# A change to a kernel

A Trainium2 kernel in Tile for eight cores. Each change is traced through the code before it is run; then its result is given, and at the end why.

## The inputs

From the reference program:

~~~python
kernel_name = 'mk_decoder_preln_d1_seqx_r4_0e44dd'
~~~

The reference program's inputs, by name, type and shape, before any split over the cores:

~~~text
x: bfloat16 [4, 512, 256]
ctx_768: bfloat16 [4, 512, 192]
L0_attn_Wq: bfloat16 [256, 256]
L0_attn_Wk: bfloat16 [256, 256]
L0_attn_Wv: bfloat16 [256, 256]
L0_attn_Wo: bfloat16 [256, 256]
L0_attn_bo: bfloat16 [256]
L0_xattn_Wq: bfloat16 [256, 256]
L0_xattn_bq: bfloat16 [256]
L0_xattn_Wkv: bfloat16 [192, 512]
L0_xattn_bkv: bfloat16 [512]
L0_xattn_Wo: bfloat16 [256, 256]
L0_xattn_bo: bfloat16 [256]
L0_ffn_gate_weight: bfloat16 [8, 256]
L0_ffn_ln_gamma: bfloat16 [256]
L0_ffn_ln_beta: bfloat16 [256]
L0_ffn_wi: bfloat16 [8, 256, 1024]
L0_ffn_wo: bfloat16 [8, 1024, 256]
L0_ffn_conf_w1: bfloat16 [128, 256]
L0_ffn_conf_b1: bfloat16 [128]
L0_ffn_conf_w2: bfloat16 [1, 128]
L0_ffn_conf_b2: bfloat16 [1]
L0_ffn_comp_w: bfloat16 [1, 256]
L0_ffn_comp_b: bfloat16 [1]
~~~

## The kernel

This version passes the check below. Parts that the changes do not touch are left out, as marked.

~~~python
import numpy as np
import ml_dtypes
import concourse.bass as bass
import concourse.tile as tile
from concourse import mybir
BF = mybir.dt.bfloat16
F32 = mybir.dt.float32
F16 = mybir.dt.float16
I32 = mybir.dt.int32
U32 = mybir.dt.uint32
ALU = mybir.AluOpType
ACTF = mybir.ActivationFunctionType
AX = mybir.AxisListType
NH = 16
EPS = 1e-5
NB = 11
ALLC = [list(range(8))]
def input_shard_spec():
    return {
        "x": (("core_a", "core_b"), None, None),
        "ctx_768": (("core_a", "core_b"), None, None),
    }
def host_tables():
# ... lines 24 to 54 left out
    e8 = np.tile(np.arange(8)[None, :], (128, 1))
    tc0 = np.concatenate(
        [np.eye(128), tri, np.ones((128, 128)), mh, 8.0 - e8, np.tile(np.arange(160)[None, :], (128, 1))], axis=1
# ... lines 58 to 65 left out
def kernel(tc, ins, outs):
# ... lines 67 to 78 left out
    ):
        cache = {}
        marks = {}
        def t(name, shape, dt=BF):
            if name not in cache:
                cache[name] = sb.tile(shape, dt, name=name)
            return cache[name]
        def psc(shape=(128, 1024), dt=F32):
            return ps.tile(list(shape), dt, name="sc", tag="sc")
        def pm(shape, dt=F32):
            return ps.tile(shape, dt, name="m", tag="m")
        def po(shape, dt=F32):
            return ps.tile(shape, dt, name="o", tag="o")
# ... lines 92 to 96 left out
        c0 = t("c0", [128, 560])
# ... lines 98 to 102 left out
        ident, tri, ones = c0[:, 0:128], c0[:, 128:256], c0[:, 256:384]
# ... lines 104 to 118 left out
        cx = t("cx", [128, 4, 256])
# ... lines 120 to 161 left out
        V = t("V", [128, 4, NH, 17])
# ... lines 163 to 167 left out
        mhf = t("mhf", [128, 8], F32)
        def swap_weights(i, cp_):
            s4 = wqkv[:, i].rearrange("p k (a two) -> p k a two", two=2)
            d4 = wsw[:, i].rearrange("p k (a two) -> p k a two", two=2)
            cp_(d4[:, :, :, 0], s4[:, :, :, 1])
            cp_(d4[:, :, :, 1], s4[:, :, :, 0])
        def mask8(eng, dst, src, hs=range(8)):
            h0, h1 = hs[0], hs[-1] + 1
            if eng == "v":
                n = h1 - h0
                nc.vector.tensor_tensor(
                    out=dst[:, h0:h1],
                    in0=src[:, None, :].to_broadcast([128, n, 128]),
                    in1=mh[:, h0:h1, None].to_broadcast([128, n, 128]),
                    op=ALU.mult,
                )
                return
            for h in hs:
                if eng == "s":
                    nc.scalar.activation(dst[:, h], src, ACTF.Copy, scale=mhf[:, h : h + 1])
                else:
                    nc.gpsimd.tensor_scalar(
                        out=dst[:, h], in0=src, scalar1=mhf[:, h : h + 1], scalar2=1.0, op0=ALU.mult, op1=ALU.mult
                    )
        xnT = t("xnT", [128, 2, 4, 2, 64])
        QTm = t("QTm", [128, 2, 2, 8, 128])
        Q2m = t("Q2m", [128, 2, 2, 8, 128])
        KT = t("KT", [128, 2, 512])
        K2T = t("K2T", [128, 2, 512])
        xq = t("xq", [128, 2, 2, 128])
        xn = t("xn", [128, 2, 2, 256])
        qr = t("qr", [128, 2, 2, 128])
        def rsqrt(o, v, eps=EPS):
            if eps:
                nc.gpsimd.tensor_scalar(out=o, in0=v, scalar1=eps, scalar2=1.0, op0=ALU.add, op1=ALU.mult)
                v = o
            marks["pow"] = nc.gpsimd.tensor_tensor(out=o, in0=v, in1=mhalf[:, 0 : o.shape[1]], op=ALU.pow)
        def s1_stats(u):
            st = t(f"st1{u}", [128, 2, 6], F32)
            mv = t(f"mv1{u}", [128, 2, 2], F32)
            for i in range(2):
                nc.vector.bn_stats(out=st[:, i], in_=xs[:, u, i])
            for i in range(2):
                nc.vector.bn_aggr(out=mv[:, i], in_=st[:, i])
            rs = t(f"rs1{u}", [128, 2], F32)
            nc.scalar.activation(rs[:], mv[:, :, 1], ACTF.Ln, bias=epsb[:, 0:1])
            nc.scalar.activation(rs[:], rs[:], ACTF.Exp, scale=-0.5)
            return mv, rs
        def s1_norm(u, mv, rs):
            for i in range(2):
                marks["xn"] = nc.vector.tensor_scalar(
                    out=xn[:, u, i], in0=xs[:, u, i], scalar1=mv[:, i, 0:1], scalar2=rs[:, i : i + 1], op0=ALU.subtract, op1=ALU.mult
                )
        def s1_transpose(u):
            sp = po([128, 2, 128])
            for k in range(2):
                for i in range(2):
                    nc.tensor.matmul(sp[:, k], lhsT=xn[:, u, i, k * 128 : (k + 1) * 128], rhs=sel[:, i], start=(i == 0), stop=(i == 1))
            nc.scalar.copy(xq[:, u], sp[:])
            for i in range(2):
                pt = pm([128, 2, 128], BF)
                for k in range(2):
                    nc.tensor.transpose(pt[:, k], xn[:, u, i, k * 128 : (k + 1) * 128], ident)
                nc.scalar.copy(xnT[:, :, 2 * u : 2 * u + 2, i, :], pt[:].rearrange("p k (a j) -> p k a j", a=2))
        def s1_qproj(u):
            qp = po([128, 2, 2, 128])
            for ct in range(2):
                for s in range(2):
                    w = wqkv[:, 0] if s == 0 else wsw[:, 0]
                    for k in range(2):
                        nc.tensor.matmul(
                            qp[:, ct, s], lhsT=w[:, k, ct * 128 : (ct + 1) * 128], rhs=xq[:, u, k], start=(k == 0), stop=(k == 1)
                        )
            return qp
        def s1_qrope(u, qp):
            tq = wk.tile([128, 2, 2, 128], BF, name="tq")
            nc.vector.tensor_tensor(
                out=tq[:], in0=qp[:], in1=tabq[:, u, None].to_broadcast([128, 2, 2, 128]), op=ALU.mult
            )
            nc.vector.tensor_tensor(out=qr[:, u], in0=tq[:, :, 0], in1=tq[:, :, 1], op=ALU.add)
        def s1_kproj(u, ct, kp):
            for s in range(2):
                w = wqkv[:, 1] if s == 0 else wsw[:, 1]
                for k in range(2):
                    nc.tensor.matmul(
                        kp[:, s],
                        lhsT=w[:, k, ct * 128 : (ct + 1) * 128],
                        rhs=xnT[:, k, 2 * u : 2 * u + 2],
                        start=(k == 0),
                        stop=(k == 1),
                    )
        def s1_krope(u, ct, kp, via_act=False):
            if via_act:
                kr = wk.tile([128, 2, 256], BF, name="kr", bufs=1)
                nc.scalar.copy(kr[:], kp)
                kp = kr[:]
            tk = wk.tile([128, 2, 256], BF, name="tk")
            nc.vector.tensor_tensor(out=tk[:], in0=kp, in1=tabk[:, u], op=ALU.mult)
            nc.vector.tensor_tensor(out=KT[:, ct, 256 * u : 256 * u + 256], in0=tk[:, 0], in1=tk[:, 1], op=ALU.add)
        def s1_v(u):
            vp = pm([128, 2, 256])
            for j in range(2):
                for k in range(2):
                    nc.tensor.matmul(vp[:, j], lhsT=xnT[:, k, 2 * u + j], rhs=wqkv[:, 2, k], start=(k == 0), stop=(k == 1))
            nc.scalar.copy(V[:, 2 * u : 2 * u + 2, :, 0:16], vp[:].rearrange("p j (h d) -> p j h d", d=16))
        def g_kv1():
            for ct in range(2):
                ks = pm([128, 2, 256])
                s1_kproj(1, ct, ks)
                s1_krope(1, ct, ks[:])
                yield
            s1_v(1)
# ... lines 280 to 283 left out
        def make_chunks(a, u):
            if a == 0:
                kts = [[0]] if u == 0 else [[0, 1], [2]]
                cs = [[(ct, kt, 0)] for g in kts for ct in range(2) for kt in g]
                cs.append([(0, 2 * u + 1, 64), (1, 2 * u + 1, 64)])
            else:
                cs = [[(ct, kt, 0)] for ct in range(2) for kt in range(4)]
            ph = {"a": a, "u": u, "total": sum(len(c) for c in cs) * 8, "n": 0, "O": None}
            return [(ph, c, i == len(cs) - 1) for i, c in enumerate(cs)]
        def scores(chunk):
            ph, c, _ = chunk
            a, u = ph["a"], ph["u"]
            sc = psc()
            n = 0
            for ct, kt, q0 in c:
                w = 128 - q0
                K, Q = (KT, QTm) if a == 0 else (K2T, Q2m)
                hw = 512 // w
                for h0 in range(0, 8, hw):
                    hn = min(8, hw)
                    nc.tensor.matmul(
                        sc[:, n : n + hn * w],
                        lhsT=K[:, ct, kt * 128 : (kt + 1) * 128],
                        rhs=Q[:, u, ct, h0 : h0 + hn, q0:128],
                        start=True,
                        stop=q0 == 0,
                    )
                    if q0:
                        nc.tensor.matmul(
                            sc[:, n : n + hn * w],
                            lhsT=ident,
                            rhs=mneg[:, None, :].to_broadcast([128, hn, w]),
                            start=False,
                            stop=True,
                        )
                    n += hn * w
            return sc
        def expo(chunk, sc):
            ph, c, _ = chunk
            u = ph["u"]
            if c[0][2] == 0:
                P = Pb[:, pcount[0] % 4]
                pcount[0] += 1
                last_exp[0] = nc.scalar.activation(P.rearrange("p h q -> p (h q)"), sc[:], ACTF.Exp, scale=0.25)
                return [P], (P[:, :, 0:64] if ph["a"] == 0 and c[0][1] == 2 * u else None)
            P = Ph[u]
            v = P[:].rearrange("p c h q -> p (c h) q")[:, :, 64:128]
            nc.scalar.activation(v, sc[:].rearrange("p (c q) -> p c q", q=64), ACTF.Exp, scale=0.25)
            return [P[:, 0], P[:, 1]], None
        def cut(v):
            if v is not None:
                n = v.shape[1]
                nc.vector.tensor_tensor(out=v, in0=v, in1=mdiag[:, None, :].to_broadcast([128, n, 64]), op=ALU.mult)
        def pv(chunk, Ps):
            ph, c, _ = chunk
            if ph["O"] is None:
                ph["O"] = po([128, NH, 17])
            Vt = V if ph["a"] == 0 else V2
            for (ct, kt, q0), P in zip(c, Ps):
                for h in range(8):
                    ph["n"] += 1
                    nc.tensor.matmul(
                        ph["O"][:, ct * 8 + h, :],
                        lhsT=P[:, h, :],
                        rhs=Vt[:, kt, ct * 8 + h, :],
                        start=ph["n"] == 1,
                        stop=ph["n"] == ph["total"],
                        skip_group_check=True,
                    )
        def attention(chunks, sides):
            active = []
            done = StopIteration
            scs = {0: scores(chunks[0])}
            s1_second_q()
            scs[1] = scores(chunks[1])
            held = []
            for i, c in enumerate(chunks):
                Ps, v = expo(c, scs[i])
                cut(v)
                if i == 9:
                    pv(c, Ps)
                    held += [10, 11]
                elif c[2] or i == 16:
                    pv(c, Ps)
                if i + 2 < len(chunks) and i not in (8, 9):
                    scs[i + 2] = scores(chunks[i + 2])
                active += [f() for f in sides.get(i, [])]
                active = [g for g in active if next(g, done) is not done]
                if i != 9 and not (c[2] or i == 16):
                    pv(c, Ps)
                for j in held:
                    scs[j] = scores(chunks[j])
                held = []
            for g in active:
                run(g)
        def run(g):
            for _ in g:
                pass
        def attn_slow(a, u, mbt):
            O = po([128, NH, 17])
            Vt = V if a == 0 else V2
            for hd in range(NH):
                ct, h = hd // 8, hd % 8
                sp = pm([128, 512])
                if a == 0:
                    nc.tensor.matmul(sp[:], lhsT=QTm[:, u, ct, h, :], rhs=KT[:, ct, :], start=True, stop=True)
                else:
                    nc.tensor.matmul(sp[:], lhsT=Q2m[:, u, ct, h, :], rhs=K2T[:, ct, :], start=True, stop=True)
                ss = wk.tile([128, 512], F32, name="ss", bufs=1)
                if a == 0:
                    nc.vector.tensor_tensor(out=ss[:], in0=sp[:], in1=mbt[:, u, :], op=ALU.add)
                else:
                    nc.vector.tensor_copy(ss[:], sp[:])
                mx = wk.tile([128, 1], F32, name="mx", bufs=1)
# ... lines 398 to 400 left out
                nc.scalar.activation(pp, ss[:], ACTF.Exp, scale=0.25, bias=mx[:])
                tp = pm([128, 4, 128], BF)
                for kt in range(4):
                    nc.tensor.transpose(tp[:, kt], pp[:, kt * 128 : (kt + 1) * 128], ident)
                pT = xnT[:, 1].rearrange("p a b j -> p a (b j)")
                nc.vector.tensor_copy(pT, tp[:])
                for kt in range(4):
                    nc.tensor.matmul(O[:, hd, :], lhsT=pT[:, kt], rhs=Vt[:, kt, hd, :], start=(kt == 0), stop=(kt == 3))
            return O
        def g_norm(a, u, getO, wo_i, res_in, res_out):
            if a == 1:
                nc.gpsimd.tensor_tensor(out=x2b[:, u], in0=x2[:, u], in1=bo2[:], op=ALU.add)
            O = getO()
            rc = rcs[:, a, u]
            nc.vector.reciprocal(rc, O[:, :, 16])
            cxh = wk.tile([128, NH, 16], BF, name="cxh")
            marks["cxh"] = nc.vector.tensor_tensor(
                out=cxh[:], in0=O[:, :, 0:16], in1=rc[:, :, None].to_broadcast([128, NH, 16]), op=ALU.mult
            )
            yield
            pt = pm([128, 2, 128], BF)
            cf2 = cxh[:].rearrange("p h d -> p (h d)")
            for k in range(2):
                nc.tensor.transpose(pt[:, k], cf2[:, k * 128 : (k + 1) * 128], ident)
            cT = wk.tile([128, 2, 128], BF, name="cT")
            nc.vector.tensor_copy(cT[:], pt[:])
            yield
            yp = pm([128, 256])
            for k in range(2):
                nc.tensor.matmul(yp[:], lhsT=cT[:, k], rhs=w3[:, wo_i, k], start=(k == 0), stop=(k == 1))
# ... lines 431 to 434 left out
        xb = t("xb", [128, 2, 256], F32)
        colT = t("colT", [128, 26], F32)
        bo2 = t("bo2", [128, 256], F32)
        bmh = t("bmh", [128, 2, 8], F32)
        def g_q2(u):
            st = t(f"st2{u}", [128, 6], F32)
            mv = t(f"mv2{u}", [128, 2], F32)
            nc.vector.bn_stats(out=st[:], in_=x2[:, u])
            nc.vector.bn_aggr(out=mv[:], in_=st[:])
            rs = t(f"rs2{u}", [128, 1], F32)
            rsqrt(rs[:], mv[:, 1:2])
            xc = wk.tile([128, 256], BF, name="xc", bufs=1)
            nc.vector.tensor_scalar(out=xc[:], in0=x2[:, u], scalar1=mv[:, 0:1], scalar2=None, op0=ALU.subtract)
            yield
            yield
            pt = pm([128, 2, 128], BF)
            for k in range(2):
                nc.tensor.transpose(pt[:, k], xc[:, k * 128 : (k + 1) * 128], ident)
            xT = wk.tile([128, 2, 128], BF, name="xT")
            nc.vector.tensor_copy(xT[:], pt[:])
            dr = wk.tile([128, 128], BF, name="dr", bufs=1)
            nc.vector.tensor_scalar(out=dr[:], in0=ident, scalar1=rs[:, 0:1], scalar2=None, op0=ALU.mult)
            yield
            qp = pm([128, 3, 128])
            for ct in range(2):
                for k in range(2):
                    nc.tensor.matmul(
                        qp[:, ct], lhsT=w3[:, 1, k, ct * 128 : (ct + 1) * 128], rhs=xT[:, k], start=(k == 0), stop=(k == 1)
                    )
            nc.tensor.matmul(qp[:, 2], lhsT=ones, rhs=dr[:], start=True, stop=True)
            R = wk.tile([128, 128], F32, name="R", bufs=1)
            nc.scalar.copy(R[:], qp[:, 2])
            q2 = wk.tile([128, 2, 128], BF, name="q2")
            def mask(eng, ct, h0, h1):
                bq, dst = colT[:, 4 + ct : 5 + ct], Q2m[:, u, ct]
                if eng == "v":
                    n = h1 - h0
                    nc.vector.scalar_tensor_tensor(
                        out=dst[:, h0:h1],
                        in0=q2[:, ct, None, :].to_broadcast([128, n, 128]),
                        scalar=bq,
                        in1=mh[:, h0:h1, None].to_broadcast([128, n, 128]),
                        op0=ALU.add,
                        op1=ALU.mult,
                    )
                    return
                for h in range(h0, h1):
                    if eng == "s":
                        nc.scalar.activation(
                            dst[:, h], q2[:, ct], ACTF.Identity, scale=mhf[:, h : h + 1], bias=bmh[:, ct, h : h + 1]
                        )
                    else:
                        nc.gpsimd.tensor_scalar(
                            out=dst[:, h], in0=q2[:, ct], scalar1=bq, scalar2=mhf[:, h : h + 1], op0=ALU.add, op1=ALU.mult
                        )
            nc.vector.tensor_tensor(out=q2[:, 0], in0=qp[:, 0], in1=R[:], op=ALU.mult)
            if u == 0:
                mask("v", 0, 0, 4)
                mask("g", 0, 4, 6)
                mask("s", 0, 6, 8)
            else:
                mask("v", 0, 0, 6)
                mask("g", 0, 6, 8)
            nc.vector.tensor_tensor(out=q2[:, 1], in0=qp[:, 1], in1=R[:], op=ALU.mult)
            mask("g", 1, 4, 8)
            mask("v", 1, 0, 4)
        z = t("z", [128, 2, 256])
        resid = t("resid", [128, 2, 256], F32)
        def g_norm34(u):
            st = t(f"st3{u}", [128, 6], F32)
            mv = t(f"mv3{u}", [128, 2], F32)
            nc.vector.bn_stats(out=st[:], in_=x3[:, u])
            nc.vector.bn_aggr(out=mv[:], in_=st[:])
            va = t(f"va{u}", [128, 2], F32)
            y = t(f"y{u}", [128, 2], F32)
            fr[u] = [mv, y[:, 1:2]]
            xc = wk.tile([128, 256], BF, name="xc", bufs=1)
            nc.vector.tensor_scalar(out=va[:, 0:1], in0=mv[:, 1:2], scalar1=1.0 + EPS, scalar2=EPS * EPS, op0=ALU.mult, op1=ALU.add)
            nc.vector.tensor_scalar(out=va[:, 1:2], in0=mv[:, 1:2], scalar1=EPS, scalar2=None, op0=ALU.add)
            nc.vector.tensor_scalar(out=xc[:], in0=x3[:, u], scalar1=mv[:, 0:1], scalar2=None, op0=ALU.subtract)
            rsqrt(y[:], va[:], 0.0)
            if u == 0:
                yield
            yield
            pt = pm([128, 2, 128], BF)
            for k in range(2):
                nc.tensor.transpose(pt[:, k], xc[:, k * 128 : (k + 1) * 128], ident)
            zT = wk.tile([128, 2, 128], BF, name="zT")
            nc.vector.tensor_copy(zT[:], pt[:])
            yield
            lp = pm([128, 8])
            for k in range(2):
                nc.tensor.matmul(lp[:], lhsT=zT[:, k], rhs=gwg[:, k], start=(k == 0), stop=(k == 1))
            l = t(f"l{u}", [128, 8], F32)
            nc.vector.scalar_tensor_tensor(out=l[:], in0=lp[:], scalar=y[:, 0:1], in1=gateb[:], op0=ALU.mult, op1=ALU.add)
            with tc.issue_after(gating(u, l).ins):
                nc.vector.tensor_scalar(
                    out=z[:, u], in0=x3[:, u], scalar1=mv[:, 0:1], scalar2=y[:, 0:1], op0=ALU.subtract, op1=ALU.mult
                )
        def residual(u):
            mv, r3 = fr[u][0:2]
            rc2 = t(f"rc2{u}", [128, 2], F32)
            nc.vector.tensor_scalar(out=rc2[:, 0:1], in0=r3, scalar1=1.0, scalar2=None, op0=ALU.add)
            nc.vector.tensor_tensor(out=rc2[:, 1:2], in0=mv[:, 0:1], in1=r3, op=ALU.mult)
            nc.vector.tensor_scalar(
                out=resid[:, u], in0=x3[:, u], scalar1=rc2[:, 0:1], scalar2=rc2[:, 1:2], op0=ALU.mult, op1=ALU.subtract
            )
# ... lines 542 to 548 left out
        def gating(u, lp):
            oh = ohc[:, 8 * u : 8 * u + 8]
            m = t(f"gm{u}", [128, 2], F32)
            nc.vector.tensor_reduce(out=m[:, 0:1], in_=lp[:], axis=AX.X, op=ALU.max)
            v = t(f"gv{u}", [128, 8], F32)
            nc.vector.scalar_tensor_tensor(out=v[:], in0=lp[:], scalar=m[:, 0:1], in1=w8, op0=ALU.is_equal, op1=ALU.mult)
            mv = t(f"gmv{u}", [128, 1], F32)
            nc.vector.tensor_reduce(out=mv[:], in_=v[:], axis=AX.X, op=ALU.max)
            lgs[u] = (lp, m)
            return nc.vector.tensor_scalar(out=oh, in0=v[:], scalar1=mv[:, 0:1], scalar2=None, op0=ALU.is_equal)
        lgs = {}
        def weight(u):
# ... lines 561 to 572 left out
        def route(u):
            oh = ohc[:, 8 * u : 8 * u + 8]
            rk = pm([128, 2, 8])
            nc.tensor.matmul(rk[:, 0], lhsT=tri, rhs=oh, start=True, stop=True)
            nc.tensor.matmul(rk[:, 1], lhsT=ones, rhs=oh, start=True, stop=True)
            P = t(f"Pm{u}", [128, 384])
            r = t(f"rt{u}", [128, 4], F32)
            sc8 = t(f"sc8{u}", [128, 8], F32)
            nc.vector.scalar_tensor_tensor(
                out=sc8[:], in0=rk[:, 0], scalar=1.0, in1=oh, op0=ALU.mult, op1=ALU.mult, accum_out=r[:, 0:1]
            )
            nc.vector.scalar_tensor_tensor(
                out=P[:, 0:256].rearrange("p (e j) -> p e j", e=8),
                in0=iota32[:, None, :].to_broadcast([128, 8, 32]),
                scalar=r[:, 0:1],
                in1=oh[:, :, None].to_broadcast([128, 8, 32]),
                op0=ALU.is_equal,
                op1=ALU.mult,
            )
            nc.vector.tensor_copy(t(f"xe{u}", [128, 4, 8], F32)[:, 3], rk[:, 1])
            return [rk, r, P]
        def gather(u, P, s0, s1, XT, on_act=(1,)):
            gp = [po([128, s1 - s0]), pm([128, s1 - s0])]
            for k in range(2):
                nc.tensor.matmul(gp[k][:], lhsT=z[:, u, k * 128 : (k + 1) * 128], rhs=P[:, s0:s1], start=True, stop=True)
            for k in range(2):
                sc_, bi = colT[:, k : k + 1], colT[:, 2 + k : 3 + k]
                if k in on_act:
                    nc.scalar.activation(XT[:, k, s0:s1], gp[k][:], ACTF.Identity, scale=sc_, bias=bi)
                else:
                    marks["XT", u] = nc.vector.tensor_scalar(
                        out=XT[:, k, s0:s1], in0=gp[k][:], scalar1=sc_, scalar2=bi, op0=ALU.mult, op1=ALU.add
                    )
# ... lines 606 to 636 left out
        def flat(ap, pat):
            return ap.rearrange(pat)
# ... lines 639 to 646 left out
        def spare(u, which, k):
            if u == 0:
                w = wix[:, k] if which == 0 else wox[:, k].rearrange("p (h i) d -> p h (i d)", h=2)
                return [w[:, 0], w[:, 1]]
            w = alias[(which, k)]
            return list(w) if isinstance(w, tuple) else [w[:, 0:1024], w[:, 1024:2048]]
        def spare_weights(u):
# ... lines 654 to 663 left out
            for k in range(3):
                s = spare(u, 1, k)
                ev = nc.values_load(xidi[0:1, k : k + 1], engines=(mybir.EngineType.Pool,), min_val=0, max_val=7)
                for h in range(2):
                    nc.gpsimd.tensor_copy(s[h], wo[:, bass.ds(ev, 1), 4 * h : 4 * h + 4].rearrange("p o i d -> p (o i d)"))
        def w_up(u, b, k, i):
            if b < 8:
                return wi[:, b, k, i * 128 : (i + 1) * 128]
            return spare(u, 0, b - 8)[k][:, i * 128 : (i + 1) * 128]
        def w_down(u, b, i):
            if b < 8:
                return wo[:, b, i]
            return spare(u, 1, b - 8)[i // 4][:, (i % 4) * 256 : (i % 4 + 1) * 256]
        def combine_matrix(u):
            P = fr[u][4]
            pt = pm([128, 3, 128], BF)
            for g in range(3):
                nc.tensor.transpose(pt[:, g], P[:, g * 128 : (g + 1) * 128], ident)
            PT = t(f"PT{u}", [128, 3, 128])
            nc.scalar.copy(PT[:], pt[:])
        hTs = [t(f"hT{u}", [128, NB, 8, 32]) for u in range(2)]
        XTs = [t(f"XT{u}", [128, 2, 352]) for u in range(2)]
        def blocks_of(g):
            return list(range(4 * g, min(NB, 4 * g + 4)))
        def g_up(u, g, hold):
            hp = psc([128, 4, 8, 32])
            hold[(u, g)] = hp
            for j, b in enumerate(blocks_of(g)):
# ... lines 692 to 701 left out
        def gelu(u, g, hold):
            nb = len(blocks_of(g))
            nc.scalar.activation(
                hTs[u][:, 4 * g : 4 * g + nb].rearrange("p b i s -> p (b i s)"),
                hold[(u, g)][:, 0:nb].rearrange("p b i s -> p (b i s)"),
                ACTF.Gelu,
            )
        def g_down(u, g):
# ... lines 710 to 722 left out
            if (u, g) == (1, 2):
                nc.vector.tensor_copy(Ys[u][0 : 32 * nb, g], yp[0 : 32 * nb])
            else:
                nc.scalar.copy(Ys[u][0 : 32 * nb, g], yp[0 : 32 * nb])
        Ys = [t(f"Y{u}", [128, 3, 256]) for u in range(2)]
        for u in range(2):
            nc.gpsimd.memset(Ys[u][96:128, 2], 0.0)
        def g_front(u):
            yield from g_norm34(u)
            if u == 0:
                yield
            yield
            fr[u] += route(u)
            yield
            gather(u, fr[u][4], 0, 256, XTs[u])
        def ohcount():
            rflat = rcs[:].rearrange("p a u h -> p (a u h)")
            lt = t("lt", [128, 64], F32)
            nc.vector.tensor_scalar(out=lt[:], in0=rflat, scalar1=1e25, scalar2=None, op0=ALU.is_lt)
            sf = t("sf", [128, 64], F32)
            cnt = t("cnt", [128, 1], F32)
            nc.vector.scalar_tensor_tensor(
                out=sf[:], in0=rflat, scalar=1e-30, in1=lt[:], op0=ALU.is_gt, op1=ALU.mult, accum_out=cnt[:]
            )
            nc.vector.tensor_copy(ohc[:, 16:17], cnt[:])
# ... lines 748 to 752 left out
        def exchange_onehots():
            with tc.collective(replica_groups=ALLC, shared_outs=[ohall[:]], sems=1) as cc:
                (recv,) = cc.sems
                cc.remote_dma_broadcast_einops(ohall[:], ohc[:], remote_sem=recv, repeat="R p f -> S p R f")
                cc.wait_inc(recv, 16, acquire=[ohall[:]])
        def capacity_sums():
            om = t("om", [128, 2, 8, 16])
            os_ = t("os", [128, 2, 16])
            for a in range(2):
                nc.vector.tensor_tensor(
                    out=om[:, a], in0=ohall[:, :, 0:16], in1=cf[:, 8 * a : 8 * a + 8, None].to_broadcast([128, 8, 16]), op=ALU.mult
                )
                with nc.allow_low_precision("sums of at most eight one-hots are exact"):
                    nc.vector.tensor_reduce(out=os_[:, a], in_=om[:, a].rearrange("p r f -> p f r"), axis=AX.X, op=ALU.add)
        def capacity():
            os_ = t("os", [128, 2, 16])
            rg = pm([128, 2, 8])
            for u in range(2):
                seq = [(tri, ohc[:, 8 * u : 8 * u + 8]), (trip, os_[:, 1, 8 * u : 8 * u + 8])]
# ... lines 772 to 776 left out
            for u in range(2):
                kk = wk.tile([128, 8], F32, name="kk")
# ... lines 779 to 783 left out
        def combine(u, gs):
            if gs[0] == 0:
                fr[u].append(pm([128, 256]))
            for g in gs:
                nc.tensor.matmul(fr[u][-1][:], lhsT=cache[f"PT{u}"][:, g], rhs=Ys[u][:, g], start=(g == 0), stop=(g == 2))
        def finish(u):
            nc.vector.scalar_tensor_tensor(
                out=fin[:, u], in0=fr[u][-1][:], scalar=keep[:, u : u + 1], in1=resid[:, u], op0=ALU.mult, op1=ALU.add
            )
        def output(u):
            with tc.collective(replica_groups=ALLC, shared_outs=[every[u]], sems=1) as cc:
                (recv,) = cc.sems
                cc.remote_dma_broadcast_einops(every[u], fin[:, u], remote_sem=recv, repeat="R p f -> S p R f")
                cc.wait_inc(recv, 16, acquire=[every[u]])
            ev_ = every[u].rearrange("p (b two) d -> p b two d", two=2)
            if u == 0:
                nc.sync.dma_start(out=ov[u], in_=ev_)
            else:
                nc.sync.dma_start(out=ov[u, :, 0:2], in_=ev_[:, 0:2])
                nc.scalar.dma_start(out=ov[u, :, 2:4], in_=ev_[:, 2:4])
        hold = {}
        def g_first():
            yield from g_up(0, 0, hold)
            gelu(0, 0, hold)
            yield from g_up(0, 1, hold)
            gelu(0, 1, hold)
            yield from g_down(0, 0)
            combine_matrix(0)
            yield 160
            gather(0, fr[0][4], 256, 352, XTs[0], (0, 1))
            yield 80
            yield from g_down(0, 1)
        def take(g, ns):
            while ns > 0:
                n = next(g, None)
                if n is None:
                    return
                ns -= n
        def moe_tail(chain, gaps, fill):
            for i, _ in enumerate(chain):
                take(fill, gaps[i])
            take(fill, 1e9)
            with tc.issue_after(marks["XT", 1].ins):
                run(g_extras(1, *fr[1][2:5]))
                spare_weights(1)
            with tc.issue_after(marks["wi"].ins):
                capacity_sums()
                for u in range(2):
# ... lines 832 to 849 left out
            run(g_down(1, 1))
            run(g_down(1, 2))
            combine(1, [0, 1, 2])
            finish(1)
            output(1)
        def g_ckv():
            ptc = pm([128, 26], BF)
            nc.tensor.transpose(ptc[:], rows[:], ident[0:26, 0:26])
            nc.vector.tensor_copy(colT[:], ptc[:])
            gate_setup()
            yield
            cxT = xs[:].rearrange("p a b (c d) -> p a (b c) d", d=128)
            for kt in range(4):
                if kt == 2:
                    yield
                pt = pm([128, 2, 128], BF)
                for k in range(2):
                    nc.tensor.transpose(pt[:, k], cx[:, kt, k * 128 : (k + 1) * 128], ident)
                nc.scalar.copy(cxT[:, :, kt], pt[:])
            def keys(ct, act):
                kp = pm([128, 512])
                for k in range(2):
                    nc.tensor.matmul(kp[:], lhsT=wkv[:, k, ct * 128 : (ct + 1) * 128], rhs=cxT[:, k], start=(k == 0), stop=(k == 1))
                b = colT[:, 6 + ct : 7 + ct]
                if act:
                    nc.scalar.activation(K2T[:, ct], kp[:], ACTF.Identity, bias=b)
                else:
                    nc.vector.tensor_scalar(out=K2T[:, ct], in0=kp[:], scalar1=b, scalar2=None, op0=ALU.add)
            def values(kt2):
                vp = pm([128, 2, 256])
                for j in range(2):
                    for k in range(2):
                        nc.tensor.matmul(vp[:, j], lhsT=cxT[:, k, 2 * kt2 + j], rhs=wkv[:, k, 256:512], start=(k == 0), stop=(k == 1))
                (nc.scalar.copy if kt2 == 0 else nc.vector.tensor_copy)(
                    V2[:, 2 * kt2 : 2 * kt2 + 2, :, 0:16], vp[:].rearrange("p j (h d) -> p j h d", d=16)
                )
            yield
            keys(0, True)
            nc.gpsimd.memset(V2[:, :, :, 16:17], 1.0)
            bvb = t("bvb", [128, 2, 128])
            for k in range(2):
                nc.gpsimd.tensor_copy(bvb[:, k], colT[:, 24 + k : 25 + k].to_broadcast([128, 128]))
            yield
            values(0)
            yield
            values(1)
            yield
            keys(1, False)
            bp = pm([128, 256])
            for k in range(2):
                nc.tensor.matmul(bp[:], lhsT=bvb[:, k], rhs=w3[:, 2, k], start=(k == 0), stop=(k == 1))
            nc.vector.tensor_tensor(out=bo2[:], in0=bp[:], in1=bob[:, 1], op=ALU.add)
            gate_bias()
        def gate_setup():
            for k in range(2):
                nc.gpsimd.tensor_scalar(
                    out=gwg[:, k], in0=colT[:, 8 + 8 * k : 16 + 8 * k], scalar1=colT[:, k : k + 1], scalar2=1.0, op0=ALU.mult, op1=ALU.mult
                )
                nc.gpsimd.tensor_copy(gwb[:, k], colT[:, 8 + 8 * k : 16 + 8 * k])
                nc.gpsimd.tensor_copy(bbc[:, k], colT[:, 2 + k : 3 + k].to_broadcast([128, 128]))
                nc.gpsimd.tensor_scalar(
                    out=bmh[:, k], in0=mhf[:], scalar1=colT[:, 4 + k : 5 + k], scalar2=1.0, op0=ALU.mult, op1=ALU.mult
                )
        def gate_bias():
            gp = pm([128, 8])
            for k in range(2):
                nc.tensor.matmul(gp[:], lhsT=bbc[:, k], rhs=gwb[:, k], start=(k == 0), stop=(k == 1))
            nc.vector.tensor_copy(gateb[:], gp[:])
        E = mybir.EngineType
        with tc.manual_schedule(engines={E.PE}):
            nc.gpsimd.tensor_copy(mhf[:], mh)
            mneg = t("mneg", [128, 64])
            nc.gpsimd.tensor_scalar(out=mneg[:], in0=mdiag, scalar1=-1.0, scalar2=30000.0, op0=ALU.add, op1=ALU.mult)
            swap_weights(0, nc.gpsimd.tensor_copy)
            swap_weights(1, nc.gpsimd.tensor_copy)
            st = s1_stats(0)
            s1_norm(0, *st)
            s1_transpose(0)
            with tc.issue_after(marks["xn"].ins):
                st = s1_stats(1)
            qp = s1_qproj(0)
            s1_qrope(0, qp)
            kp = psc([128, 2, 2, 256])
            s1_kproj(0, 0, kp[:, 0])
            s1_kproj(0, 1, kp[:, 1])
            s1_norm(1, *st)
            mask8("g", QTm[:, 0, 1], qr[:, 0, 1])
            mask8("v", QTm[:, 0, 0], qr[:, 0, 0], range(0, 5))
            s1_krope(0, 0, kp[:, 0], True)
            mask8("s", QTm[:, 0, 0], qr[:, 0, 0], range(5, 8))
            s1_krope(0, 1, kp[:, 1], True)
            s1_transpose(1)
            s1_v(0)
            def s1_second_q():
                qp = s1_qproj(1)
                s1_qrope(1, qp)
                mask8("g", QTm[:, 1, 1], qr[:, 1, 1])
                mask8("v", QTm[:, 1, 0], qr[:, 1, 0])
            for u in range(2):
                nc.gpsimd.tensor_tensor(out=xb[:, u], in0=xo[:, u], in1=bob[:, 0], op=ALU.add)
            phases = [make_chunks(a, u) for a in range(2) for u in range(2)]
            OP = [p[0][0] for p in phases]
            def g_chain(u):
                yield from g_norm(0, u, lambda: OP[u]["O"], 0, xb[:, u], x2[:, u])
                yield from g_q2(u)
            def g_chain3(u):
                yield from g_norm(1, u, lambda: OP[2 + u]["O"], 2, x2b[:, u], x3[:, u])
                yield from g_front(u)
            fill = g_first()
            attention(
                sum(phases, []),
                {
                    1: [g_kv1],
                    2: [lambda: g_chain(0)],
                    4: [g_ckv],
                    9: [lambda: g_chain(1)],
                    17: [lambda: g_chain3(0)],
                },
            )
            with tc.issue_after(last_exp[0].ins):
                nc.scalar.preload_act_table_set("gelu_and_others")
            def second():
                for n, _ in enumerate(g_chain3(1)):
                    if n == 0:
                        with tc.issue_after(marks["cxh"].ins):
                            run(g_extras(0, *fr[0][2:5]))
                    if n == 2:
                        with tc.issue_after(marks["pow"].ins):
                            spare_weights(0)
                        ohcount()
                    if n == 4:
                        exchange_onehots()
                    yield
            moe_tail(second(), [450, 400, 1850, 450, 1150, 750, 0], fill)
        tc.no_sync_barrier()
        pc = pm([128, 8])
        nc.tensor.matmul(pc[:], lhsT=ones, rhs=ohall[:, :, 16], start=True, stop=True)
        tot = t("tot", [1, 1], F32)
        nc.vector.tensor_reduce(out=tot[:], in_=pc[0:1, :], axis=AX.X, op=ALU.add)
        flag = t("flag", [1, 1], I32)
        nc.vector.tensor_copy(flag[:], tot[:])
        rv = nc.values_load(flag[0:1, 0:1], min_val=0, max_val=65536)
        with tc.If(rv < 65536):
            mbt = cx[:].rearrange("p a b -> p (a b)").rearrange("p (a b) -> p a b", a=2)
            nc.sync.dma_start(out=mbt, in_=mb_d[bass.ds(hh, 1)].rearrange("o p u w -> (o p) u w"))
            for u in range(2):
                run(g_norm(0, u, lambda: attn_slow(0, u, mbt), 0, xb[:, u], x2[:, u]))
                run(g_q2(u))
            for u in range(2):
                run(g_norm(1, u, lambda: attn_slow(1, u, None), 2, x2b[:, u], x3[:, u]))
                run(g_front(u))
            run(g_extras(0, *fr[0][2:5]))
# ... lines 1002 to 1006 left out
~~~

## The check

Each version is built for the chip and then run in the instruction-level simulator with its race detector on. The run must end, and the outputs must be finite and agree with the reference within bounds. A version can fail by a data race, a semaphore race, a deadlock, NaN or inf, wrong values, a read of memory that it has not written, or a refusal by the build. The simulator fills memory that was never written with NaN and refuses most reads of bytes that still belong to an earlier tile. Tile gives a tile its slot at its first write; tiles of one tag take their slots in the order in which the code first writes them, while other ready work may be reordered; a deadlock over slots is found when the kernel is built.

## Change 1, to the kernel above

~~~diff
--- before.py
+++ after.py
@@ -258,9 +258,9 @@
                     )
         def s1_krope(u, ct, kp, via_act=False):
             if via_act:
-                kr = wk.tile([128, 2, 256], BF, name="kr", bufs=1)
-                nc.scalar.copy(kr[:], kp)
-                kp = kr[:]
+                kr = t(f"Y{ct}", [128, 3, 256])[:, 0:2]
+                marks["kr"] = nc.scalar.copy(kr, kp)
+                kp = kr
             tk = wk.tile([128, 2, 256], BF, name="tk")
             nc.vector.tensor_tensor(out=tk[:], in0=kp, in1=tabk[:, u], op=ALU.mult)
             nc.vector.tensor_tensor(out=KT[:, ct, 256 * u : 256 * u + 256], in0=tk[:, 0], in1=tk[:, 1], op=ALU.add)
@@ -306,9 +306,9 @@
                         lhsT=K[:, ct, kt * 128 : (kt + 1) * 128],
                         rhs=Q[:, u, ct, h0 : h0 + hn, q0:128],
                         start=True,
-                        stop=q0 == 0,
+                        stop=q0 == 0 or u == 1,
                     )
-                    if q0:
+                    if q0 and u == 0:
                         nc.tensor.matmul(
                             sc[:, n : n + hn * w],
                             lhsT=ident,
@@ -329,7 +329,7 @@
             P = Ph[u]
             v = P[:].rearrange("p c h q -> p (c h) q")[:, :, 64:128]
             nc.scalar.activation(v, sc[:].rearrange("p (c q) -> p c q", q=64), ACTF.Exp, scale=0.25)
-            return [P[:, 0], P[:, 1]], None
+            return [P[:, 0], P[:, 1]], (v if u == 1 else None)
         def cut(v):
             if v is not None:
                 n = v.shape[1]
@@ -350,31 +350,30 @@
                         stop=ph["n"] == ph["total"],
                         skip_group_check=True,
                     )
-        def attention(chunks, sides):
-            active = []
-            done = StopIteration
+        def attention(chunks, gens, plan):
+            def step(i, where):
+                for g in plan.get((i, where), "").split():
+                    next(gens[g], None)
             scs = {0: scores(chunks[0])}
-            s1_second_q()
+            step(0, "Q")
             scs[1] = scores(chunks[1])
-            held = []
             for i, c in enumerate(chunks):
                 Ps, v = expo(c, scs[i])
                 cut(v)
-                if i == 9:
+                early = c[2] or i == 16
+                if early:
                     pv(c, Ps)
-                    held += [10, 11]
-                elif c[2] or i == 16:
-                    pv(c, Ps)
+                step(i, "A")
                 if i + 2 < len(chunks) and i not in (8, 9):
                     scs[i + 2] = scores(chunks[i + 2])
-                active += [f() for f in sides.get(i, [])]
-                active = [g for g in active if next(g, done) is not done]
-                if i != 9 and not (c[2] or i == 16):
+                step(i, "B")
+                if i == 9:
+                    for j in (10, 11):
+                        scs[j] = scores(chunks[j])
+                    step(i, "H")
+                if not early:
                     pv(c, Ps)
-                for j in held:
-                    scs[j] = scores(chunks[j])
-                held = []
-            for g in active:
+            for g in gens.values():
                 run(g)
         def run(g):
             for _ in g:
@@ -446,14 +445,13 @@
             xc = wk.tile([128, 256], BF, name="xc", bufs=1)
             nc.vector.tensor_scalar(out=xc[:], in0=x2[:, u], scalar1=mv[:, 0:1], scalar2=None, op0=ALU.subtract)
             yield
-            yield
             pt = pm([128, 2, 128], BF)
             for k in range(2):
                 nc.tensor.transpose(pt[:, k], xc[:, k * 128 : (k + 1) * 128], ident)
             xT = wk.tile([128, 2, 128], BF, name="xT")
-            nc.vector.tensor_copy(xT[:], pt[:])
             dr = wk.tile([128, 128], BF, name="dr", bufs=1)
-            nc.vector.tensor_scalar(out=dr[:], in0=ident, scalar1=rs[:, 0:1], scalar2=None, op0=ALU.mult)
+            with tc.issue_after(nc.vector.tensor_copy(xT[:], pt[:]).ins):
+                nc.vector.tensor_scalar(out=dr[:], in0=ident, scalar1=rs[:, 0:1], scalar2=None, op0=ALU.mult)
             yield
             qp = pm([128, 3, 128])
             for ct in range(2):
@@ -462,14 +460,12 @@
                         qp[:, ct], lhsT=w3[:, 1, k, ct * 128 : (ct + 1) * 128], rhs=xT[:, k], start=(k == 0), stop=(k == 1)
                     )
             nc.tensor.matmul(qp[:, 2], lhsT=ones, rhs=dr[:], start=True, stop=True)
-            R = wk.tile([128, 128], F32, name="R", bufs=1)
-            nc.scalar.copy(R[:], qp[:, 2])
             q2 = wk.tile([128, 2, 128], BF, name="q2")
             def mask(eng, ct, h0, h1):
                 bq, dst = colT[:, 4 + ct : 5 + ct], Q2m[:, u, ct]
                 if eng == "v":
                     n = h1 - h0
-                    nc.vector.scalar_tensor_tensor(
+                    marks["mask"] = nc.vector.scalar_tensor_tensor(
                         out=dst[:, h0:h1],
                         in0=q2[:, ct, None, :].to_broadcast([128, n, 128]),
                         scalar=bq,
@@ -487,7 +483,9 @@
                         nc.gpsimd.tensor_scalar(
                             out=dst[:, h], in0=q2[:, ct], scalar1=bq, scalar2=mhf[:, h : h + 1], op0=ALU.add, op1=ALU.mult
                         )
-            nc.vector.tensor_tensor(out=q2[:, 0], in0=qp[:, 0], in1=R[:], op=ALU.mult)
+            Rs = wk.tile([128, 128], F32, name="R", bufs=1)
+            nc.vector.tensor_copy(Rs[:], qp[:, 2])
+            nc.vector.tensor_tensor(out=q2[:, 0], in0=qp[:, 0], in1=Rs[:], op=ALU.mult)
             if u == 0:
                 mask("v", 0, 0, 4)
                 mask("g", 0, 4, 6)
@@ -495,7 +493,8 @@
             else:
                 mask("v", 0, 0, 6)
                 mask("g", 0, 6, 8)
-            nc.vector.tensor_tensor(out=q2[:, 1], in0=qp[:, 1], in1=R[:], op=ALU.mult)
+            with tc.issue_after(marks["mask"].ins):
+                nc.vector.tensor_tensor(out=q2[:, 1], in0=qp[:, 1], in1=Rs[:], op=ALU.mult)
             mask("g", 1, 4, 8)
             mask("v", 1, 0, 4)
         z = t("z", [128, 2, 256])
@@ -513,8 +512,6 @@
             nc.vector.tensor_scalar(out=va[:, 1:2], in0=mv[:, 1:2], scalar1=EPS, scalar2=None, op0=ALU.add)
             nc.vector.tensor_scalar(out=xc[:], in0=x3[:, u], scalar1=mv[:, 0:1], scalar2=None, op0=ALU.subtract)
             rsqrt(y[:], va[:], 0.0)
-            if u == 0:
-                yield
             yield
             pt = pm([128, 2, 128], BF)
             for k in range(2):
@@ -729,8 +726,6 @@
             nc.gpsimd.memset(Ys[u][96:128, 2], 0.0)
         def g_front(u):
             yield from g_norm34(u)
-            if u == 0:
-                yield
             yield
             fr[u] += route(u)
             yield
@@ -856,16 +851,19 @@
             ptc = pm([128, 26], BF)
             nc.tensor.transpose(ptc[:], rows[:], ident[0:26, 0:26])
             nc.vector.tensor_copy(colT[:], ptc[:])
-            gate_setup()
+            for k in range(2):
+                nc.gpsimd.tensor_scalar(
+                    out=bmh[:, k], in0=mhf[:], scalar1=colT[:, 4 + k : 5 + k], scalar2=1.0, op0=ALU.mult, op1=ALU.mult
+                )
             yield
             cxT = xs[:].rearrange("p a b (c d) -> p a (b c) d", d=128)
-            for kt in range(4):
-                if kt == 2:
-                    yield
-                pt = pm([128, 2, 128], BF)
-                for k in range(2):
-                    nc.tensor.transpose(pt[:, k], cx[:, kt, k * 128 : (k + 1) * 128], ident)
-                nc.scalar.copy(cxT[:, :, kt], pt[:])
+            for h in range(2):
+                pt = pm([128, 2, 2, 128], BF)
+                for j in range(2):
+                    for k in range(2):
+                        nc.tensor.transpose(pt[:, k, j], cx[:, 2 * h + j, k * 128 : (k + 1) * 128], ident)
+                nc.scalar.copy(cxT[:, :, 2 * h : 2 * h + 2], pt[:])
+            yield
             def keys(ct, act):
                 kp = pm([128, 512])
                 for k in range(2):
@@ -883,8 +881,9 @@
                 (nc.scalar.copy if kt2 == 0 else nc.vector.tensor_copy)(
                     V2[:, 2 * kt2 : 2 * kt2 + 2, :, 0:16], vp[:].rearrange("p j (h d) -> p j h d", d=16)
                 )
-            yield
             keys(0, True)
+            with tc.issue_after(marks["pow"].ins):
+                gate_setup()
             nc.gpsimd.memset(V2[:, :, :, 16:17], 1.0)
             bvb = t("bvb", [128, 2, 128])
             for k in range(2):
@@ -892,13 +891,15 @@
             yield
             values(0)
             yield
+            keys(1, False)
+            yield
             values(1)
             yield
-            keys(1, False)
             bp = pm([128, 256])
             for k in range(2):
                 nc.tensor.matmul(bp[:], lhsT=bvb[:, k], rhs=w3[:, 2, k], start=(k == 0), stop=(k == 1))
             nc.vector.tensor_tensor(out=bo2[:], in0=bp[:], in1=bob[:, 1], op=ALU.add)
+            yield
             gate_bias()
         def gate_setup():
             for k in range(2):
@@ -907,9 +908,6 @@
                 )
                 nc.gpsimd.tensor_copy(gwb[:, k], colT[:, 8 + 8 * k : 16 + 8 * k])
                 nc.gpsimd.tensor_copy(bbc[:, k], colT[:, 2 + k : 3 + k].to_broadcast([128, 128]))
-                nc.gpsimd.tensor_scalar(
-                    out=bmh[:, k], in0=mhf[:], scalar1=colT[:, 4 + k : 5 + k], scalar2=1.0, op0=ALU.mult, op1=ALU.mult
-                )
         def gate_bias():
             gp = pm([128, 8])
             for k in range(2):
@@ -929,22 +927,24 @@
                 st = s1_stats(1)
             qp = s1_qproj(0)
             s1_qrope(0, qp)
-            kp = psc([128, 2, 2, 256])
-            s1_kproj(0, 0, kp[:, 0])
-            s1_kproj(0, 1, kp[:, 1])
+            kps = [psc([128, 2, 256]), psc([128, 2, 256])]
+            s1_kproj(0, 0, kps[0])
+            s1_kproj(0, 1, kps[1])
             s1_norm(1, *st)
+            s1_krope(0, 0, kps[0][:], True)
             mask8("g", QTm[:, 0, 1], qr[:, 0, 1])
             mask8("v", QTm[:, 0, 0], qr[:, 0, 0], range(0, 5))
-            s1_krope(0, 0, kp[:, 0], True)
-            mask8("s", QTm[:, 0, 0], qr[:, 0, 0], range(5, 8))
-            s1_krope(0, 1, kp[:, 1], True)
+            s1_krope(0, 1, kps[1][:], True)
+            with tc.issue_after(marks["kr"].ins):
+                mask8("s", QTm[:, 0, 0], qr[:, 0, 0], range(5, 8))
             s1_transpose(1)
             s1_v(0)
-            def s1_second_q():
+            def g_second_q():
                 qp = s1_qproj(1)
                 s1_qrope(1, qp)
                 mask8("g", QTm[:, 1, 1], qr[:, 1, 1])
                 mask8("v", QTm[:, 1, 0], qr[:, 1, 0])
+                yield
             for u in range(2):
                 nc.gpsimd.tensor_tensor(out=xb[:, u], in0=xo[:, u], in1=bob[:, 0], op=ALU.add)
             phases = [make_chunks(a, u) for a in range(2) for u in range(2)]
@@ -958,12 +958,31 @@
             fill = g_first()
             attention(
                 sum(phases, []),
+                {"q": g_second_q(), "kv": g_kv1(), "ck": g_ckv(), "c0": g_chain(0), "c1": g_chain(1), "c3": g_chain3(0)},
                 {
-                    1: [g_kv1],
-                    2: [lambda: g_chain(0)],
-                    4: [g_ckv],
-                    9: [lambda: g_chain(1)],
-                    17: [lambda: g_chain3(0)],
+                    (0, "Q"): "q",
+                    (2, "B"): "c0",
+                    (3, "B"): "c0 kv",
+                    (4, "B"): "c0 kv ck",
+                    (5, "B"): "kv c0",
+                    (6, "B"): "c0",
+                    (7, "B"): "ck",
+                    (8, "B"): "ck",
+                    (9, "B"): "c1 ck",
+                    (9, "H"): "c1",
+                    (10, "B"): "c1 ck",
+                    (11, "B"): "ck",
+                    (12, "B"): "c1",
+                    (13, "B"): "c1",
+                    (14, "B"): "ck",
+                    (15, "B"): "ck",
+                    (17, "B"): "c3",
+                    (18, "A"): "c3",
+                    (19, "A"): "c3",
+                    (21, "A"): "c3",
+                    (22, "A"): "c3",
+                    (23, "B"): "c3",
+                    (25, "A"): "c3",
                 },
             )
             with tc.issue_after(last_exp[0].ins):
~~~

### Trace

1. Hunks in order.
 - `s1_krope`: `kr` moves from a `wk` tile to columns 0:2 of `Y0`/`Y1`; adds `marks["kr"]`.
 - `scores`: the mask matmul is kept only for `u == 0`.
 - `expo`: returns `v` of `Ph[1]` to `cut`.
 - `attention`: side generators are driven by a plan of (i, place).
 - `g_q2`: one yield removed; `dr` ordered behind the `xT` copy; `R` becomes `Rs`, copied by VectorE; second `q2` ordered after a mask.
 - `g_norm34`, `g_front`: the `u == 0` yields go.
 - `g_ckv`: `bmh` pulled out of `gate_setup`; two 1 KiB transposes per half; `keys(1)` before `values(1)`; more yields.
 - Prologue: `kps` is two `sc` tiles instead of one; krope and masks reordered; `g_second_q` is a generator.

2. `kr`. `t(f"Y{ct}", [128, 3, 256])` finds the tile made earlier by `Ys = [t(f"Y{u}", [128, 3, 256]) ...]`, with the same shape and dtype. The gpsimd memset writes `Ys[u][96:128, 2]`; `kr` is columns 0:2, so the zeros survive. Does a stale `kr` value reach `combine`? It reads `Ys[u][:, g]`. For g 0 and 1, four blocks give `0 : 32 * 4`, all 128 rows overwritten by `scalar.copy`. For g=2, three blocks give 96 rows and the memset gives the rest. The `tk` read of `kr` is tracked on the same tile. Closed.

3. `kps`. Each is 2x256 fp32 = 2 KiB, one bank, within the `sc` slot. `kps[0]` is a tile and `s1_kproj` indexes `kp[:, s]`, as `g_kv1` does with `ks`. The slot frees after `nc.scalar.copy(kr, kp)`, which waits only on earlier PE work, so `scores(chunks[0])` can get its slot. The scalar masks under `issue_after(marks["kr"].ins)` wait for the ct=1 copy, which depends on `s1_kproj(0, 1)`, earlier on PE than any score. No cycle, whatever the number of `sc` buffers.

4. Masking for u=1. The chunk with q0=64 is index 9: cts 0 and 1 at kt 3. The score matmul has `start=True, stop=True`, 8x64=512 columns per ct, 1024 in all. `v` is `P` viewed `[128, 16, 64]`; `cut` broadcasts `mdiag` to `[128, 16, 64]`, a legal VectorE in-place product in SBUF. Is it the same mask? `mneg` is `(mdiag - 1) * 30000`, so blocked entries gave exp of about -7500, zero; now they are multiplied by `mdiag`. The sum comes from the ones column of `V`, after the cut. `early` puts `pv(9)` after `cut(v)`. Equivalent.

5. Chunk indices: phase (0,0) has 3 chunks (0-2), (0,1) has 4+2+1=7 (3-9), (1,0) is 10-17 and (1,1) 18-25. `early` holds for 2, 9, 16, 17, 25, as before. Every score is issued once: `i + 2` except i 8 and 9, with 10 and 11 at i=9.

6. `q` and `kv`. `step(0, "Q")` runs `g_second_q` fully before `scores(chunks[1])`; `QTm[:, 1]` is first needed by chunk 3, scored at i=1. `kv` runs at 3B (ct 0), 4B (ct 1), 5B (`s1_v(1)`). Chunk 7 (ct 0, kt 2) is scored at i=5, chunk 8 at i=6, chunk 9 at i=7: all after both `KT` halves. `pv(7)` at i=7 follows `V` kt 2 at 5B. Closed.

7. `c0` and `c1`. As printed, the segments are: O and `cxh`; `cT`; `yp` plus the start of `g_q2`; `xT`/`dr`; `qp` and masks: five. Lines 431-434 are left out; a yield there would shift things. The plan gives `c0` at 2,3,4,5,6 and `c1` at 9B, 9H, 10, 12, 13: five each, consistent. At 2B `pv(2)` has finished phase 0; at 9B `pv(9)` has finished phase 1. `Q2m[:, 0]` is written at 6B, read by `scores(10)` at i=9. `Q2m[:, 1]` at 13B, read by `scores(18)` at i=16. Both hold, even with one late step for `c1`.

8. `ck` has eight segments at 4B, 7B, 8B, 9B, 10B, 11B, 14B, 15B.
 - 4B: `colT`, `bmh`; masks need both at 6B.
 - 7B: `cxT`; 8B: `keys(0)`, before `scores(10)`.
 - 9B: `values(0)`, before `pv(10)` and `pv(11)`.
 - 10B: `keys(1)`, before `scores(14)` at i=12.
 - 11B: `values(1)`, before `pv(12)` (ct 0, kt 2) at i=12.
 - 14B: `bo2`, before `x2b` at 17B; 15B: `gateb`, before `l` at 22A.
 
 Is `marks["pow"]` set at 8B? `c0`'s third step at 4B traces `rsqrt` with eps, which sets it. Waiting on that Pool instruction cannot close a cycle: it does not depend on `gate_setup`. `gwb` and `bbc` are written at 8B, read at 15B.

9. `cxT` layout. `pt` is `[128, 2, 2, 128]` BF, 1 KiB in one bank, indexed (k, j); `cxT[:, :, 2h:2h+2]` is (k, kt, d). They agree. Each transpose writes 128 unit-step bf16 elements from an aligned start, so the pairs of the Trainium skill's PSUM page fall on whole words. `xs` is read last by `s1_norm(1)`, traced earlier, so the overwrite is ordered.

10. `g_q2` body. `Rs` is written from `qp[:, 2]` by VectorE before use; the products read one PSUM and one SBUF input, within the Trainium skill's limit of one PSUM tensor input on VectorE. `marks["mask"]` is set by `mask("v", 0, ...)` for both u before the `issue_after`. `dr` needs `rs` from Pool, the `xT` copy needs PE transposes already issued; nothing turns back.

11. `c3`. Segments: cxh; cT; yp plus the start of norm34; zT; logits and gating; route; gather: seven, at 17B, 18A, 19A, 21A, 22A, 23B, 25A. At 17B `pv(17)` has completed O of phase 2, so its `o` slot can pass on before `pv(18)`. Gather at 25A comes after `pv(25)`; its `po` may have to wait for the reads of O of phase 3, which depend on no later PE instruction. `fr[0]` has five entries before `fr[0][2:5]`. `second()` counts only u=1 yields, which are unchanged.

12. Are any names orphaned? `s1_second_q` and `sides` appear only in the replaced code. `xc` and `dr` with `bufs=1` are each read on PE before the next user writes: `c0` by 6B, `c1` from 10B, `c3` from 19A. Closed.

13. No fault is found. The riskiest new access is `V2` kt 2 in `pv(12)`, closed by `(11, "B"): "ck"`, with only one iteration to spare; next is `kr` in `Y0`/`Y1`, closed by the full rewrite of columns 0 and 1. Left-out lines 431-434 and the tail remain as residual risk. The forecast is that the version passes.

Verdict before the run: it passes the check (chance of passing: 88 in 100).

### Result

The version passed the check.

## Why change 1 passed

A near version read memory that it had not written, or went out of bounds:

~~~text
concourse.bass_interp.WorkerFailure: Worker process crashed during simulation: 1 (exit code 1), 2 (exit code 1), 3 (exit code 1), 4 (exit code 1), 5 (exit code 1), 6 (exit code 1), 7 (exit code 1), 8 (exit code 1)
Worker 1 raised RuntimeError: Attempt to read data for sbuf tensor bmh_215 (id: 47) accessed memory that's uninitialized
(The other workers' errors are in this exception's `raised`, and on stderr.)
~~~

From that version to this one:

~~~diff
--- before.py
+++ after.py
@@ -852,4 +852,8 @@
             nc.tensor.transpose(ptc[:], rows[:], ident[0:26, 0:26])
             nc.vector.tensor_copy(colT[:], ptc[:])
+            for k in range(2):
+                nc.gpsimd.tensor_scalar(
+                    out=bmh[:, k], in0=mhf[:], scalar1=colT[:, 4 + k : 5 + k], scalar2=1.0, op0=ALU.mult, op1=ALU.mult
+                )
             yield
             cxT = xs[:].rearrange("p a b (c d) -> p a (b c) d", d=128)
@@ -905,7 +909,4 @@
                 nc.gpsimd.tensor_copy(gwb[:, k], colT[:, 8 + 8 * k : 16 + 8 * k])
                 nc.gpsimd.tensor_copy(bbc[:, k], colT[:, 2 + k : 3 + k].to_broadcast([128, 128]))
-                nc.gpsimd.tensor_scalar(
-                    out=bmh[:, k], in0=mhf[:], scalar1=colT[:, 4 + k : 5 + k], scalar2=1.0, op0=ALU.mult, op1=ALU.mult
-                )
         def gate_bias():
             gp = pm([128, 8])
@@ -963,6 +964,6 @@
                     (2, "B"): "c0",
                     (3, "B"): "c0 kv",
-                    (4, "B"): "c0 kv",
-                    (5, "B"): "kv c0 ck",
+                    (4, "B"): "c0 kv ck",
+                    (5, "B"): "kv c0",
                     (6, "B"): "c0",
                     (7, "B"): "ck",
~~~

The dependence that the near version broke is `bmh`. `mask("s", 0, 6, 8)`, taken only for `u == 0`, reads `bmh[:, ct, h : h + 1]` as its ScalarE bias. The change moves the `gate_setup()` call behind `keys(0, True)`, the third segment of `g_ckv`, which the plan runs at `(8, "B")`. The masks run in the fifth segment of `c0`, at `(6, "B")`.

What keeps the read right is the separate `bmh` loop in the first segment of `g_ckv`, with `(4, "B"): "c0 kv ck"`. The write is traced before the read, so Tile orders ScalarE behind Pool.

The near version still wrote `bmh` inside `gate_setup()` and started `ck` at `(5, "B")`. Its third segment was again at 8B, two iterations after the read at 6B. A read traced before its write gets no wait for that write, and the message names this tensor: `bmh_215` "accessed memory that's uninitialized". `colT`, written at 5B there, already preceded 6B, so moving the `bmh` loop is the decisive edit.

In the kernel before the change, the first segment of `g_ckv` called `gate_setup()` with the `bmh` lines in it, and `4: [g_ckv]` started it at iteration 4. The rule comes from the code and the message.

On a chip. No chip run of this version is shown, and a pass in the simulator leaves that open.

The trace in hindsight. The forecast was right. Step 8 decided it: it puts `colT` and `bmh` at 4B and the masks at 6B.

Step 7 is false in "Both hold, even with one late step for `c1`". The last `c1` entry is `(13, "B")`; a sixth segment would run only in the final `run(g)` loop, after `scores(18)`.

Step 1 is wrong on the size of the transposes in "two 1 KiB transposes per half": each half of `g_ckv` issues four transposes of 256 bytes a partition into one 1 KiB tile, as step 9 has it.

Steps 7 and 11 counted segments across left-out lines 431-434. The near message likely settles the doubt: with a hidden yield the masks would have run in that final loop, after `bmh` was written.

To carry over. When a setup call is moved to a later segment of a generator, check each tensor it writes against the plan step of its first reader, including a reader on one engine for one value of `u`.
